# A change to a kernel

A Trainium2 kernel in raw Bass. Each change is traced through the code before it is run; then its result is given, and at the end why.

## The inputs

From the reference program:

~~~python
kernel_name = 'mk_adaln_ffn_d1_seqx_r2_b56b73'
~~~

The reference program's inputs, by name, type and shape:

~~~text
x: float32 [16, 512, 512]
fside_Bx1x1024x16_0: float32 [16, 1, 512, 16]
cond_1024: float32 [16, 512]
L0_cond_W: float32 [512, 512]
L0_cond_fc_bias: float32 [512]
L0_ffn_w_router: float32 [512, 16]
L0_ffn_b_router: float32 [16]
L0_ffn_w1: float32 [2048, 512]
L0_ffn_b1: float32 [2048]
L0_ffn_w2: float32 [512, 2048]
L0_ffn_b2: float32 [512]
~~~

## The kernel

This version passes the check below. Parts that the changes do not touch are left out, as marked.

~~~python
from contextlib import ExitStack
import concourse.bass as bass
from concourse import mybir
P = 128
NB = 16
NTOK = 512
D = 512
NE = 16
KC = D // P
TOPK = 4
ROWS = NB * NTOK
TILE = 512
FULL = (ROWS * TOPK - NE * (TILE - 1) + TILE - 1) // TILE
HALF = TILE // 2
HALVES = (ROWS * TOPK - FULL * TILE + NE * (HALF - 1)) // HALF
NTILE = FULL + (HALVES + 1) // 2
SLOTS = 4 * NB
LAG = 28
RING = 12
LRING = RING * TILE
LREG = LRING + TILE // 2
W = D + 16
RANK = 16
SUM = 256
NSUM = ROWS // SUM
ZP = 6 * RANK
ZB = ZP + 2
WARM = 48
PRE = 46
LATE = 36
MORE = 39, 43, 55
EARLY = 12
AHEAD = EARLY + 8
ALU = mybir.AluOpType
ACT = mybir.ActivationFunctionType
AX = mybir.AxisListType
# ... lines 37 to 40 left out
LOWRANK_SCALE = 1.0 / (512 * 16)
HI, LO = 0, 1
def unlocked_by(j):
    return (j + 19) // 4 - 1 if j < FULL else NB
def chunks(j):
    return 2 if j == NTILE - 1 and HALVES % 2 == 1 else 4
def experts(j):
    return 1 if j < FULL else chunks(j) // 2
def x_buffer(s):
    return s if s < 4 else s % 2
def x_in(s):
    return 16 if s < 4 else 16 * ((s - 4) // 2 + 2)
def row_buffer(b):
    return b % 3 if b < 6 else b % 2
def rows_sent(b):
    return 64 * sum(row_buffer(i) == row_buffer(b) for i in range(b + 1))
def rows_before(b):
    return max((i for i in range(b) if row_buffer(i) == row_buffer(b)), default=None)
def result_buffers():
    used, at = [], {}
    for j in range(NTILE):
        n = 2 if j < LATE else 3 if j < MORE[0] or j >= MORE[2] else 4 if j < MORE[1] else 5
        used.append(min(range(n), key=lambda k: (at.get(k, -1), k)))
        at[used[-1]] = j
    return used
RESULT_BUFFER = result_buffers()
def result_buffer(j):
    return RESULT_BUFFER[j]
def results_sent(j):
    return 16 * sum(chunks(i) for i in range(j + 1) if result_buffer(i) == result_buffer(j))
def results_before(j):
    return max((i for i in range(j) if result_buffer(i) == result_buffer(j)), default=None)
def turn_counts():
    batch, tile, n, taken = {}, {}, 0, []
    for s in range(LAG + NTILE):
        if 1 <= s <= SLOTS:
            batch[s - 1] = n
            taken.append(None)
            n += 1
        if 0 <= s - LAG + 1 < NTILE:
            for c in range(chunks(s - LAG + 1)):
                tile[s - LAG + 1, c] = n
                taken.append(len(tile))
                n += 1
    return batch, tile, taken
TURN_BATCH, TURN_TILE, TAKEN = turn_counts()
def rows_in(j):
    return sum(16 * (experts(i) + 1) for i in range(j % 2, j + 1, 2))
def per_half(j):
    return sum(experts(i) for i in range(j + 1))
def adaln_ffn(nc, xT, xrow, fvT, fuT, cond, fc, wT, wrT, br, w1T, b1T, w2T, b2R, outT):
    with ExitStack() as ctx:
        def sb(name, shape, dt):
            return ctx.enter_context(nc.sbuf_tensor(name, shape, dt))
        def sem(name):
            return ctx.enter_context(nc.semaphore(name))
        xg = nc.dram_tensor("xg", (LREG * NE, W), F32, kind="Internal").ap()
        yt = nc.dram_tensor("yt", (ROWS * TOPK, D), F32, kind="Internal").ap()
        table = nc.dram_tensor("table", (P, 8), I32, kind="Internal").ap()
        gbd = nc.dram_tensor("gbd", (NB, D), F32, kind="Internal").ap()
# ... lines 101 to 136 left out
        lim = sb("lim", [P, NE], F32)
        ix = sb("ix", [P, 3, 4, TOPK], I32)
        thr = sb("thr", [NE, NE], F32)
        cmp = sb("cmp", [NE, NE], F32)
# ... lines 141 to 148 left out
        order = sb("order", [P, 2], I32)
        above = sb("above", [P, 4, TOPK - 1], F32)
        kth = sb("kth", [P, 4], F32)
        idd = sb("idd", [P, 4], F32)
# ... lines 153 to 155 left out
        lay = [ctx.enter_context(nc.psum_tensor(f"lay{c}", [P, 512], F32)) for c in range(2)]
        trn = [ctx.enter_context(nc.psum_tensor(f"trn{c}", [P, 512], F32)) for c in range(2)]
        hid = ctx.enter_context(nc.psum_tensor("hid", [P, 512], F32))
        rps = ctx.enter_context(nc.psum_tensor("rps", [P, 512], F32))
        yps = [ctx.enter_context(nc.psum_tensor(f"yps{c}", [P, 512], F32)) for c in range(2)]
# ... lines 161 to 173 left out
        w1x = (w1c, w2c)
        grows = [grow[:, n, :, :] for n in range(2)]
        grows.append(ys[:, :, :, :].rearrange("p n c d -> p (n c d)")[:, 8 * D - 4 * W:].rearrange("p (q w) -> p q w", w=W))
        growis = [g.bitcast(I32) for g in grows]
        yss = (ys[:, 0, :, :], ys[:, 1, :, :], stx, grow[:, 0, :, 0:D], grow[:, 1, :, 0:D])
        b2f = fu
# ... lines 180 to 189 left out
        s_fv, s_fu, s_c, s_br, s_gb, s_ws, s_t0, s_tb, s_pad, s_b2 = (
            sem(n) for n in ("s_fv", "s_fu", "s_c", "s_br", "s_gb", "s_ws", "s_t0", "s_tb", "s_pad", "s_b2"))
        s_sc = [[sem(f"s_sc_{n}_{q}") for q in range(4)] for n in range(3)]
        s_y = [sem(f"s_y_{n}") for n in range(5)]
        s_yin = [sem(f"s_yin_{n}") for n in range(len(yin))]
# ... lines 195 to 209 left out
        block = ctx.enter_context(nc.Block())
        @block.sync
        def _(sp):
            def load_x(s):
                if s >= 4:
                    sp.wait_ge(v_xl, s - 3 if s < 6 else s - 1)
                sp.dma_start(stx[:, x_buffer(s), :], xT[s]).then_inc(s_x[x_buffer(s)], 16)
            def load_v(b):
                if b > 0:
                    sp.wait_ge(v_v, b)
                sp.dma_start(fv[:, :, :], fvT[b]).then_inc(s_fv, 16)
            def load_u(b):
                if b > 0:
                    sp.wait_ge(v_u, b)
                if b > 1:
                    sp.wait_ge(p_lt, b - 1)
                sp.dma_start(fu[0:ZP, :], fuT[b]).then_inc(s_fu, 16)
                sp.dma_start(fu[ZP:ZB, :], gbd[b:b + 1, :].broadcast_to([2, D])).then_inc(s_fu, 16)
            load_v(0)
            for s in range(4):
                load_x(s)
            for k in range(KC):
                sp.dma_start(wst[:, k, :], wT[k]).then_inc(s_w[k], 16)
            sp.dma_start(fu[0:ZP, :], fuT[0]).then_inc(s_fu, 16)
            load_v(1)
            sp.wait_ge(s_gb, 16)
            sp.dma_start(fu[ZP:ZB, :], gbd[0:1, :].broadcast_to([2, D])).then_inc(s_fu, 16)
            load_x(4)
            load_x(5)
            sp.wait_ge(v_c, 2)
            for dst, src in ((brc[0:NE, :], br), (wrz[:, :, 0:NE], wrT), (b1c[:, :], b1T)):
                sp.dma_start(dst, src).then_inc(s_br, 16)
            sp.wait_ge(g_z, 5)
            sp.dma_start(table, tzero[:, :, :].rearrange("p h f -> p (h f)")).then_inc(s_t0, 16)
            r = [sp.alloc_register(f"r_sp{n}") for n in range(4)]
            def load_tile(j):
                b = unlocked_by(j)
                if j >= FULL:
                    sp.wait_ge(s_tb, 16 * (NB + 2))
                    b = NB - 1
                else:
                    sp.wait_ge(s_tb, 16 * (b + 1))
                n, size = (experts(j), HALF) if j >= FULL else (1, TILE)
                at = []
                for h in range(n):
                    sp.reg_load(r[2 * (j % 2) + h], table[j:j + 1, 4 * h + 1:4 * h + 2])
                    at.append(sp.snap(r[2 * (j % 2) + h], min_val=0, max_val=LREG * NE - size))
                for i in range(b + 1):
                    if i + 3 > b or i == 5:
                        for q in range(4):
                            sp.wait_ge(s_sc[row_buffer(i)][q], rows_sent(i))
                if j >= FULL:
                    sp.wait_ge(s_pad, 16 * NE)
                if j < 2:
                    sp.wait_ge(v_wl, KC)
                else:
                    sp.wait_ge(p_tn, TURN_TILE[j - 2, 3] + 1)
                    sp.wait_ge(v_id, j - 1)
                    sp.wait_ge(v_w1, per_half(j - 2))
                for h in range(n):
                    sp.dma_start(gr[:, j % 2, size // P * h:size // P * (h + 1), :], xg[bass.DynSlice(at[h], size), :].rearrange(
                        "(p c) d -> p c d", p=P)).then_inc(s_gr[j % 2], 16)
                sp.dma_start(tabi[:, j % 2, :, :].rearrange("p h f -> p (h f)"),
                             table[j:j + 1, :].broadcast_to([P, 8])).then_inc(s_gr[j % 2], 16)
            def load_sum(i):
                n = len(xin)
                if i >= n:
                    sp.wait_ge(v_sum, 2 * (i - n) + 2)
                sp.dma_start(xin[i % n], xrow[i * SUM:(i + 1) * SUM, :].rearrange(
                    "(p h) d -> p h d", p=P)).then_inc(s_xr[i % n], 16)
            def load_parts(i):
                sp.dma_start(yin[i % len(yin)], yt[i * SUM * TOPK:(i + 1) * SUM * TOPK, :].rearrange(
                    "(p r) d -> p r d", p=P)).then_inc(s_yin[i % len(yin)], 16)
            for s in range(LAG + NTILE):
                b, q = divmod(s, 4)
                j = s - LAG
                if s + 6 < SLOTS:
                    load_x(s + 6)
                if q == 2 and b + 1 < NB:
                    load_u(b + 1)
                if q == 2 and b + 2 < NB:
                    load_v(b + 2)
                if 2 <= s < 2 + NE:
                    sp.dma_start(w1f[:, s - 2, :], w1T[s - 2]).then_inc(s_ws, 16)
                    sp.dma_start(w2f[:, s - 2, :], w2T[s - 2]).then_inc(s_ws, 16)
                if LAG <= s < LAG + 3 * NE and (s - LAG) % 3 == 0:
                    e = (s - LAG) // 3
                    sp.dma_start(xg[e * LREG:e * LREG + HALF, :],
                                 xrow.rearrange("r d -> (r d)")[0:HALF * W].rearrange("(r d) -> r d", d=W)
                                 ).then_inc(s_pad, 16)
                if 0 <= j + 2 < NTILE:
                    load_tile(j + 2)
                if s == SLOTS + 16:
                    sp.wait_ge(p_tn, TURN_BATCH[SLOTS - 1] + 1)
                    sp.wait_ge(v_ix, NB)
                    sp.wait_ge(v_p2, NE)
                    sp.wait_ge(v_w2, PRE)
                    sp.wait_ge(p_lt, NB)
                    sp.wait_ge(v_u, NB)
                    sp.dma_start(b2f[:, :], b2R).then_inc(s_b2, 16)
                if s == SLOTS + 16 + 8:
                    for n in (3, 4):
                        sp.wait_ge(s_y[n], results_sent(max(i for i in range(NTILE) if result_buffer(i) == n)))
                if SLOTS + 16 <= s < SLOTS + 16 + EARLY:
                    load_sum(s - SLOTS - 16)
            for n, j in enumerate((NTILE - 2, NTILE - 1)):
                sp.wait_ge(p_tn, TURN_TILE[j, chunks(j) - 1] + 1)
                sp.wait_ge(v_id, j + 1)
                for m in range(2):
                    load_sum(EARLY + 2 * n + m)
            sp.wait_ge(v_w1, per_half(NTILE - 1))
            for i in range(EARLY + 4, len(xin)):
                load_sum(i)
            sp.wait_ge(p_y, 4 * NTILE - 4 + chunks(NTILE - 1))
            for j in range(NTILE - 3, NTILE):
                sp.wait_ge(s_y[result_buffer(j)], results_sent(j))
            def load_last(h):
                sp.dma_start(yin[(NSUM - 1) % len(yin)][:, 4 * h:4 * h + 4, :],
                             yt[(NSUM - 1) * SUM * TOPK:NSUM * SUM * TOPK, :].rearrange(
                                 "(p r) d -> p r d", p=P)[:, 4 * h:4 * h + 4, :]).then_inc(s_last[h], 16)
            for i in range(len(yin)):
                load_parts(i)
            for i in range(NSUM - 1):
                sp.wait_ge(v_sum, 2 * i + 2)
                if i + len(yin) < NSUM - 1:
                    load_parts(i + len(yin))
                elif i + len(yin) == NSUM - 1:
                    for h in range(2):
                        load_last(h)
                sp.dma_start(outT[i * SUM:(i + 1) * SUM, :].rearrange("(p h) d -> p h d", p=P),
                             ys[:, i // 2 % 2, i % 2 * 2:i % 2 * 2 + 2, :]).then_inc(s_out[i % 4], 16)
                if i + len(xin) < NSUM:
                    load_sum(i + len(xin))
            i = NSUM - 1
            for h in range(2):
                sp.wait_ge(v_sum, 2 * i + 2 * h + 2)
                sp.dma_start(outT[i * SUM:(i + 1) * SUM, :].rearrange("(p h) d -> p h d", p=P)[:, h, :],
                             ys[:, i // 2 % 2, i % 2 * 2 + h, :]).then_inc(s_last[h], 16)
            for h in range(2):
                sp.wait_ge(s_last[h], 32)
            for n in range(4):
                sp.wait_ge(s_out[n], 16 * ((NSUM - 1 - n + 3) // 4))
        @block.gpsimd
        def _(pool):
            pool.memset(idf[:, :], 0.0).then_inc(g_z, 1)
            pool.memset(upper[:, :], 0.0).then_inc(g_z, 1)
            pool.memset(base[:, :], 0.0).then_inc(g_z, 1)
            pool.memset(tzero[:, :, 0:2], 0).then_inc(g_z, 1)
            pool.memset(tzero[:, :, 2:4], HALF).then_inc(g_z, 1)
            pool.wait_ge(g_z, 5)
            pool.affine_select(out=idf[:, :], in_=idf[:, :], compare_op=ALU.not_equal, fill=1.0, base=0,
                               pattern=[[-1, P]], channel_multiplier=1).then_inc(g_id, 1)
            pool.affine_select(out=upper[:, :], in_=upper[:, :], compare_op=ALU.is_ge, fill=1.0, base=0,
                               pattern=[[-1, P]], channel_multiplier=1).then_inc(g_up, 1)
            for p, each, first in ((0, LRING, 0), (32, HALF, HALF), (64, 0, 1)):
                pool.wait_ge(g_up, 1 + p // 32)
                pool.iota(base[p:p + 1, :], [[each, NE]], base=first, channel_multiplier=0,
                          allow_small_or_imprecise_dtypes=True).then_inc(g_up, 1)
            pool.wait_ge(g_up, 4)
            pool.iota(tokid[:, :], [[TOPK * P, SLOTS]], base=0, channel_multiplier=TOPK).then_inc(g_tok, 1)
            pool.iota(thr[:, :], [[TILE, NE]], base=TILE, channel_multiplier=0,
                      allow_small_or_imprecise_dtypes=True).then_inc(g_k, 1)
            pool.iota(spare[:, :], [[0, 1]], base=96, channel_multiplier=1,
                      allow_small_or_imprecise_dtypes=True).then_inc(g_k, 1)
            pool.iota(ebase[:, :], [[0, 1]], base=HALF, channel_multiplier=LREG,
                      allow_small_or_imprecise_dtypes=True).then_inc(g_k, 1)
            pool.iota(tval[:, :, 0], [[0, 2]], base=0, channel_multiplier=1).then_inc(g_k, 1)
            pool.memset(tval[:, :, 1:4], 0).then_inc(g_k, 1)
            pool.iota(twice[:, :], [[0, 1]], base=2 * 96, channel_multiplier=2,
                      allow_small_or_imprecise_dtypes=True).then_inc(g_k, 1)
            pool.iota(hoff[:, :], [[HALF, 2]], base=0, channel_multiplier=0,
                      allow_small_or_imprecise_dtypes=True).then_inc(g_k, 1)
            pool.iota(lim[:, :], [[LREG, NE]], base=LREG, channel_multiplier=0,
                      allow_small_or_imprecise_dtypes=True).then_inc(g_k, 1)
            pool.iota(order[:, :], [[1, 2]], base=0, channel_multiplier=2).then_inc(g_k, 1)
            pool.memset(sumk[:, :], 0.0).then_inc(g_s, 1)
            for k in range(KC):
                pool.wait_ge(g_s, k + 1)
                pool.affine_select(out=sumk[:, :], in_=sumk[:, :], compare_op=ALU.not_equal, fill=1.0, base=-2 * NE * k,
                                   pattern=[[-1, NE]], channel_multiplier=1).then_inc(g_s, 1)
            def place_rows(b, q):
                pool.wait_ge(v_ix, b + 1)
                j = 4 * (b - RING + 3) - 1
                if j >= 0:
                    pool.wait_ge(s_gr[j % 2], 32 * (j // 2 + 1))
                    pool.wait_ge(s_gr[1 - j % 2], 32 * ((j - 1) // 2 + 1))
                for k in range(TOPK):
                    pool.indirect_dma_start(
                        out=xg, out_offset=bass.IndirectOffsetOnAxis(ap=ix[:, row_buffer(b), q, k:k + 1], axis=0),
                        in_=grows[row_buffer(b)][:, q, :], in_offset=None).then_inc(s_sc[row_buffer(b)][q], 16)
            def place_tiles(n):
                pool.wait_ge(v_tb, n + 1)
                if n == 0:
                    pool.wait_ge(s_t0, 16)
                else:
                    pool.wait_ge(s_tb, 16 * n)
                if n < NB:
                    pool.indirect_dma_start(out=table, out_offset=bass.IndirectOffsetOnAxis(ap=tpos[:, 0:1], axis=0),
                                            in_=tval[:, :, :].rearrange("e h f -> e (h f)"),
                                            in_offset=None).then_inc(s_tb, 16)
                    return
                for h in range(2):
                    pool.indirect_dma_start(out=table.rearrange("r (h f) -> (r h) f", h=2),
                                            out_offset=bass.IndirectOffsetOnAxis(ap=thalf[:, h:h + 1], axis=0),
                                            in_=tval[:, h, :], in_offset=None).then_inc(s_tb, 16)
            def send(j, c):
                if c % 2 == 0:
                    pool.wait_ge(a_y, 2 * j + c // 2 + 1)
                else:
                    pool.wait_ge(v_y, 2 * j + c // 2 + 1)
                pool.indirect_dma_start(
                    out=yt, out_offset=bass.IndirectOffsetOnAxis(ap=ids[:, j % 8, c:c + 1], axis=0),
                    in_=yss[result_buffer(j)][:, c, :], in_offset=None, bounds_check=ROWS * TOPK - 1,
                    oob_is_err=False).then_inc(s_y[result_buffer(j)], 16)
            for s in range(LAG + NTILE + 2):
                b, q = divmod(s, 4)
                j = s - LAG - 2
                first = s <= LAG + 2 or SLOTS + 3 <= s
                if 0 <= s - 7 < SLOTS and first:
                    place_rows((s - 7) // 4, (s - 7) % 4)
                if 0 <= j < NTILE:
                    for c in range(chunks(j)):
                        send(j, c)
                if 0 <= s - 7 < SLOTS and not first:
                    place_rows((s - 7) // 4, (s - 7) % 4)
                if q == 0 and 2 <= b <= NB:
                    place_tiles(b - 2)
                if s == 4 * (NB + 1) + 1:
                    place_tiles(NB - 1)
                if s == 4 * (NB + 1) + 4:
                    place_tiles(NB)
        @block.scalar
        def _(act):
            r = [act.alloc_register(f"r_act{n}") for n in range(6)]
            def split_w(k):
                act.wait_ge(s_w[k], 16)
                act.activation(wls[:, k, HI, :], wst[:, k, :], ACT.Copy).then_inc(a_wh, 1)
            def split_x(s):
                b, q = divmod(s, 4)
                act.wait_ge(s_x[x_buffer(s)], x_in(s))
                if b >= 2:
                    act.wait_ge(p_w, 4 * (b - 1))
                act.activation(xs[:, b % 2, :, HI, q * P:(q + 1) * P],
                               stx[:, x_buffer(s), :].rearrange("p (k t) -> p k t", k=KC), ACT.Copy).then_inc(a_xh, 1)
            def split_v(b):
                act.wait_ge(s_fv, 16 * (b + 1))
                if b > 0:
                    act.wait_ge(p_z, b)
                act.activation(vw[:, :, :, HI, :], fv[:, :, :].unsqueeze(2).broadcast_to([P, KC, 3, RANK]),
                               ACT.Copy).then_inc(a_v, 1)
            def split_u(b):
                act.wait_ge(s_fu, 32 * (b + 1))
                if b > 0:
                    act.wait_ge(p_w, 4 * b)
                act.activation(uw[:, :], fu[0:ZB, :], ACT.Copy).then_inc(a_u, 1)
            def split_z(b):
                act.wait_ge(p_z, b + 1)
                if b > 0:
                    act.wait_ge(p_w, 4 * b)
                act.activation(zs[0:ZP, :], hid[0:ZP, :], ACT.Copy, scale=LOWRANK_SCALE).then_inc(a_z, 1)
            def gelu(s):
                b, q = divmod(s, 4)
                if rows_before(b) is not None:
                    act.wait_ge(s_sc[row_buffer(b)][q], rows_sent(rows_before(b)))
                act.wait_ge(p_w, s + 1)
                act.activation(grows[row_buffer(b)][:, q, 0:D], lay[s % 2][:, :], ACT.Gelu).then_inc(a_gel, 1)
            def take_batch(s):
                n, h = TURN_BATCH[s], s % 2
                act.wait_ge(p_tn, n + 1)
                if s >= 2:
                    act.wait_ge(p_r, s // 2)
                else:
                    act.wait_ge(v_xl, 4)
                act.activation(gs[:, :, h * P:(h + 1) * P], trn[n % 2][:, :].rearrange("p (k t) -> p k t", k=KC),
                               ACT.Copy).then_inc(a_tn, 1)
            def take_tile(j, c):
                n = TURN_TILE[j, c]
                act.wait_ge(p_tn, n + 1)
                if j > 0:
                    act.wait_ge(p_f1, j)
                act.activation(gsb[:, :, HI, c * P:(c + 1) * P],
                               trn[n % 2][:, :].rearrange("p (k t) -> p k t", k=KC), ACT.Copy).then_inc(a_tn, 1)
            def split_w1(j, h):
                if j == 0:
                    act.wait_ge(s_ws, 32 * NE)
                act.wait_ge(s_gr[j % 2], rows_in(j))
                if j > 0:
                    act.wait_ge(p_f1, j)
                if h == 1:
                    act.wait_ge(p_y, 4 * PRE)
                act.reg_load(r[2 * (j % 3) + h], tabi[0:1, j % 2, h, 0:1])
                e = act.snap(r[2 * (j % 3) + h], min_val=0, max_val=NE - 1)
                act.activation(w1x[h][:, HI, :], w1f[:, bass.DynSlice(e, 1), :].rearrange("p a d -> p (a d)"),
                               ACT.Copy).then_inc(a_w1, 1)
                return e
            def presplit_w2(e):
                act.wait_ge(p_w, SLOTS)
                act.activation(w2h[:, e, :], w2f[:, e, :], ACT.Copy).then_inc(a_p2, 1)
            def hidden(j, e):
                act.wait_ge(p_f1, j + 1)
                if j > 0:
                    act.wait_ge(v_hl, j)
                n = TILE if j < FULL else HALF
                for h in range(len(e)):
                    act.activation(hv[:, h * n:(h + 1) * n], hid[:, h * n:(h + 1) * n], ACT.Relu,
                                   bias=b1c[:, bass.DynSlice(e[h], 1)]).then_inc(a_hv, 1)
            def split_hidden(j):
                act.wait_ge(a_hv, per_half(j))
                if j > 0:
                    act.wait_ge(p_y, 4 * j)
                n = chunks(j) * P
                act.activation(hh[:, 0:n], hv[:, 0:n], ACT.Copy).then_inc(a_hh, 1)
            def split_w2(j, e):
                if j > 0:
                    act.wait_ge(p_y, 4 * j)
                act.activation(w2c[:, HI, :], w2f[:, bass.DynSlice(e, 1), :].rearrange("p a d -> p (a d)"),
                               ACT.Copy).then_inc(a_w2, 1)
            def result(j, c):
                n = 2 * j + c // 2
                act.wait_ge(p_y, 4 * j + c + 1)
                if results_before(j) is not None:
                    act.wait_ge(s_y[result_buffer(j)], results_sent(results_before(j)))
                elif result_buffer(j) == 2:
                    act.wait_ge(v_xl, SLOTS)
                    act.wait_ge(p_r, SLOTS // 2)
                elif result_buffer(j) > 2:
                    b = NB - 5 + result_buffer(j)
                    for q in range(4):
                        act.wait_ge(s_sc[row_buffer(b)][q], rows_sent(b))
                if j == 1:
                    for q in range(4):
                        act.wait_ge(s_sc[2][q], rows_sent(5))
                act.activation(yss[result_buffer(j)][:, c, :], yps[c % 2][:, :], ACT.Copy).then_inc(a_y, 1)
            for dst, src in ((gb, cond), (fcr, fc)):
                act.dma_start(dst, src).then_inc(s_c, 16)
            split_v(0)
            act.wait_ge(v_one, 1)
            act.activation(zs[ZP:ZB, :], hv[ZP:ZB, :], ACT.Copy).then_inc(a_one, 1)
            act.wait_ge(v_gb, 1)
            act.dma_start(gbd, gb).then_inc(s_gb, 16)
            for s in range(4):
                split_x(s)
            for k in range(KC):
                split_w(k)
            split_z(0)
            split_u(0)
            expert = {}
            for s in range(LAG + NTILE + 1):
                b, q = divmod(s, 4)
                j = s - LAG
                if q == 0 and 1 <= b < NB:
                    split_z(b)
                if s + 4 < SLOTS:
                    split_x(s + 4)
                if q == 1 and b + 1 < NB:
                    split_v(b + 1)
                if 0 <= j - 1 < PRE:
                    split_w2(j - 1, expert[j - 1][0])
                if q == 2 and 1 <= b <= NB:
                    if b == 1:
                        act.wait_ge(v_c, 3)
                    act.activation(warm[:, :], ones[:, 0:1], ACT.Exp)
                    act.wait_ge(v_sub, b)
                    act.activation(lexp[:, :, :], lsub[:, :, :], ACT.Exp).then_inc(a_exp, 1)
                if s < SLOTS:
                    gelu(s)
                if s == 1:
                    act.wait_ge(s_br, 48)
                if 1 <= s <= SLOTS:
                    take_batch(s - 1)
                if 0 <= j < NTILE:
                    hidden(j, expert[j])
                if 0 <= j + 1 < NTILE:
                    expert[j + 1] = []
                for c in range(4):
                    if 0 <= j + 1 < NTILE and c < chunks(j + 1):
                        take_tile(j + 1, c)
                    if 0 <= j - 1 and c % 2 == 0 and c < chunks(j - 1):
                        result(j - 1, c)
                    if 0 <= j + 1 < NTILE and c - 2 + experts(j + 1) in (0, 1) and c < 2:
                        expert[j + 1].append(split_w1(j + 1, c - 2 + experts(j + 1)))
                if q == 3 and b + 1 < NB:
                    split_u(b + 1)
                if 0 <= j < NTILE:
                    split_hidden(j)
                if SLOTS + 2 <= s < SLOTS + 2 + NE // 2:
                    for e in range(2):
                        presplit_w2(2 * (s - SLOTS - 2) + e)
        @block.vector
        def _(dve):
            chain = [0]
            def step(ins):
                chain[0] += 1
                ins.then_inc(v_k, 1)
                dve.wait_ge(v_k, chain[0])
            def four(make):
                for q in range(4):
                    chain[0] += 1
                    make(q).then_inc(v_k, 1)
                dve.wait_ge(v_k, chain[0])
            r = [dve.alloc_register(f"r_dve{n}") for n in range(6)]
            def split_w(k):
                dve.wait_ge(a_wh, k + 1)
                dve.tensor_tensor(wls[:, k, LO, :], wst[:, k, :], wls[:, k, HI, :].bitcast(F32),
                                  ALU.subtract).then_inc(v_wl, 1)
            def split_x(s):
                b, q = divmod(s, 4)
                cols = slice(q * P, (q + 1) * P)
                dve.wait_ge(a_xh, s + 1)
                dve.tensor_tensor(xs[:, b % 2, :, LO, cols], stx[:, x_buffer(s), :].rearrange("p (k t) -> p k t", k=KC),
                                  xs[:, b % 2, :, HI, cols].bitcast(F32), ALU.subtract).then_inc(v_xl, 1)
            def split_v(b):
                dve.wait_ge(a_v, b + 1)
                dve.tensor_tensor(vw[:, :, :, LO, :], fv[:, :, :].unsqueeze(2).broadcast_to([P, KC, 3, RANK]),
                                  vw[:, :, :, HI, :].bitcast(F32), ALU.subtract).then_inc(v_v, 1)
            def split_u(b):
                dve.wait_ge(a_u, b + 1)
                dve.tensor_tensor(uw[64:ZB - 1, :], fu[64:ZB - 1, :], uw[64:ZB - 1, :].bitcast(F32),
                                  ALU.subtract).then_inc(v_u, 1)
            def split_z(b):
                dve.wait_ge(a_z, b + 1)
                dve.scalar_tensor_tensor(zs[32:64, :], hid[32:64, :], LOWRANK_SCALE, zs[32:64, :].bitcast(F32),
                                         ALU.mult, ALU.subtract).then_inc(v_z, 1)
            def take_tile(j, c):
                n = TURN_TILE[j, c]
                dve.wait_ge(a_tn, n + 1)
                dve.tensor_tensor(gsb[:, :, LO, c * P:(c + 1) * P],
                                  trn[n % 2][:, :].rearrange("p (k t) -> p k t", k=KC),
                                  gsb[:, :, HI, c * P:(c + 1) * P].bitcast(F32), ALU.subtract).then_inc(v_tn, 1)
            def take_ids(j):
                dve.wait_ge(s_gr[j % 2], rows_in(j))
                if j >= 8:
                    dve.wait_ge(s_y[result_buffer(j - 8)], results_sent(j - 8))
                last = tabi[:, j % 2, :, 3:4].unsqueeze(2).broadcast_to([P, 2, 2, TOPK - 1])
                step(dve.tensor_tensor(above[:, :, :].rearrange("p (h c) k -> p h c k", h=2),
                                       gri[:, j % 2, :, D + 1:D + 4].rearrange("p (h c) k -> p h c k", h=2),
# ... lines 646 to 652 left out
                step(dve.tensor_tensor(skip[:, :].rearrange("p (h c) -> p h c", h=2),
                                       order[:, :].unsqueeze(1).broadcast_to([P, 2, 2]),
                                       tabi[:, j % 2, :, 2:3].broadcast_to([P, 2, 2]), ALU.is_lt))
                dve.scalar_tensor_tensor(ids[:, j % 8, :], skip[:, :], float(TOPK * ROWS), idd[:, :],
                                         ALU.mult, ALU.max).then_inc(v_id, 1)
            def logits(b):
                dve.wait_ge(p_r, 2 * b + 2)
                if b > 0:
                    dve.wait_ge(p_lt, b)
                dve.tensor_scalar(lgT, rps[:, :], brc[:, 0:1], None, ALU.add).then_inc(v_lg, 1)
            def choose(b):
                lgs = rps[:, 256:256 + 4 * NE].rearrange("p (q e) -> p q e", q=4)
                dve.wait_ge(p_lt, b + 1)
                step(dve.tensor_reduce(lmax[:, :], lgs, AX.X, ALU.max))
                dve.tensor_tensor(lsub[:, :, :], lgs, lmax[:, :].unsqueeze(2).broadcast_to([P, 4, NE]),
                                  ALU.subtract).then_inc(v_sub, 1)
            def choose_rest(b):
# ... lines 670 to 674 left out
                four(lambda q: dve.max(top[:, q, :], prob[:, q, 0:NE]))
                step(dve.memset(top[:, :, TOPK:8], -1.0))
                four(lambda q: dve.match_replace(rep[:, q, :], top[:, q, :], prob[:, q, :], -2.0))
                if b > 0:
                    dve.wait_ge(p_rk, b)
                dve.tensor_scalar(keep[:, :, :], rep[:, :, 0:NE], -1.5, None, ALU.is_lt).then_inc(v_keep, 1)
                dve.wait_ge(v_keep, b + 1)
                dve.tensor_reduce(msum[:, :], keep[:, :, :].rearrange("p q e -> p e q"), AX.X,
                                  ALU.add).then_inc(v_ms, 1)
            def place(b):
# ... lines 685 to 696 left out
                if b == 0:
                    dve.wait_ge(g_tok, 1)
                if rows_before(b) is not None:
                    for q in range(4):
                        dve.wait_ge(s_sc[row_buffer(b)][q], rows_sent(rows_before(b)))
                step(dve.tensor_copy(growis[row_buffer(b)][:, :, D], tokid[:, 4 * b:4 * b + 4]))
                step(dve.tensor_scalar(growis[row_buffer(b)][:, :, D + 1:D + 4], stop8[:, :, 0:TOPK - 1], -1.0, None, ALU.add))
                dve.tensor_scalar(ix[:, row_buffer(b), :, :], stop8[:, :, 0:TOPK], -1.0, None, ALU.add).then_inc(v_ix, 1)
            def full_tiles(b):
                dve.wait_ge(p_cnt, b + 1)
                dve.tensor_copy(cnt[:, :], rps[0:NE, 450:451]).then_inc(v_cnt, 1)
                dve.wait_ge(v_cnt, b + 1)
                step(dve.tensor_scalar(cmp[:, :], thr[:, :], cnt[:, 0:1], None, ALU.is_le))
                step(dve.tensor_reduce(fnew[:, :], cmp[:, :], AX.X, ALU.add))
                step(dve.tensor_tensor(isnew[:, :], fnew[:, :], fold[:, :], ALU.subtract))
                step(dve.tensor_copy(tpair[:, 0:1], fold[:, :]))
                dve.tensor_copy(tpair[:, 1:2], isnew[:, :]).then_inc(v_ta, 1)
            def partial_tiles():
                step(dve.scalar_tensor_tensor(cnt[:, :], fold[:, :], -float(TILE), cnt[:, :], ALU.mult, ALU.add))
                step(dve.tensor_scalar(isnew[:, :], cnt[:, :], 0.5, None, ALU.is_gt))
                step(dve.tensor_scalar(tsec[:, :], cnt[:, :], HALF + 0.5, None, ALU.is_gt))
                step(dve.tensor_tensor(tnum[:, :], isnew[:, :], tsec[:, :], ALU.add))
                step(dve.tensor_scalar(tpair[:, 0:1], fold[:, :], 2.0, None, ALU.mult))
                dve.tensor_copy(tpair[:, 1:2], tnum[:, :]).then_inc(v_ta, 1)
            def list_ends(n):
                if n == 0:
                    dve.wait_ge(g_k, 9)
                else:
                    dve.wait_ge(s_tb, 16 * n)
                step(dve.tensor_scalar(tover[:, :], fold[:, :], RING - 0.5, -float(LRING), ALU.is_gt, ALU.mult))
                step(dve.scalar_tensor_tensor(tover[:, :], fold[:, :], float(TILE), tover[:, :], ALU.mult, ALU.add))
                step(dve.tensor_tensor(tover[:, :], tover[:, :], ebase[:, :], ALU.add))
            def tile_rows(n):
                dve.wait_ge(p_pos, n + 1)
                list_ends(n)
                step(dve.tensor_tensor(tdif[:, :], rps[0:NE, 452:453], spare[:, :], ALU.subtract))
                step(dve.scalar_tensor_tensor(tpos[:, :], tdif[:, :], isnew[:, 0:1], spare[:, :], ALU.mult, ALU.add))
                step(dve.tensor_tensor(tval[:, :, 1], tover[:, 0:1].broadcast_to([NE, 2]), hoff[:, :], ALU.add))
                step(dve.tensor_scalar(tval[:, :, 3], tover[:, 0:1].broadcast_to([NE, 2]), float(TILE - 1), None, ALU.add))
                dve.tensor_copy(fold[:, :], fnew[:, :]).then_inc(v_tb, 1)
                dve.wait_ge(v_tb, n + 1)
            def half_rows():
# ... lines 739 to 742 left out
                step(dve.scalar_tensor_tensor(tdif[:, :], tdif[:, :], tsec[:, 0:1], twice[:, :], ALU.mult, ALU.add))
                step(dve.tensor_scalar(thalf[:, 1:2], tdif[:, :], 1.0, None, ALU.add))
                step(dve.scalar_tensor_tensor(tskip[:, :], tnum[:, :], float(HALF), cnt[:, :], ALU.mult, ALU.subtract))
                step(dve.tensor_copy(tval[:, 0, 2:3], tskip[:, :]))
                step(dve.tensor_tensor(tskip[:, :], tover[:, :], tskip[:, :], ALU.subtract))
                step(dve.tensor_tensor(tover[:, :], tover[:, :], cnt[:, :], ALU.add))
                step(dve.tensor_copy(tval[:, 0, 1:2], tskip[:, :]))
                step(dve.tensor_scalar(tval[:, 0, 3:4], tskip[:, :], float(HALF - 1), None, ALU.add))
                step(dve.tensor_scalar(tval[:, 1, 1:2], tover[:, :], -float(HALF), None, ALU.add))
                dve.tensor_scalar(tval[:, 1, 3:4], tover[:, :], -1.0, None, ALU.add).then_inc(v_tb, 1)
            def split_w1(j, h):
                if j == 0:
                    dve.wait_ge(s_ws, 32 * NE)
                dve.wait_ge(s_gr[j % 2], rows_in(j))
                dve.reg_load(r[2 * (j % 3) + h], tabi[0:1, j % 2, h, 0:1])
                e = dve.snap(r[2 * (j % 3) + h], min_val=0, max_val=NE - 1)
                dve.wait_ge(a_w1, per_half(j - 1) + h + 1)
                dve.tensor_tensor(w1x[h][:, LO, :], w1f[:, bass.DynSlice(e, 1), :].rearrange("p a d -> p (a d)"),
                                  w1x[h][:, HI, :].bitcast(F32), ALU.subtract).then_inc(v_w1, 1)
                return e
            def presplit_w2(e):
                dve.wait_ge(p_w, SLOTS)
                dve.wait_ge(a_p2, e + 1)
                dve.tensor_tensor(w2l[:, e, :], w2f[:, e, :], w2h[:, e, :].bitcast(F32), ALU.subtract).then_inc(v_p2, 1)
            def split_w2(j, e):
                dve.wait_ge(a_w2, j + 1)
                dve.tensor_tensor(w2c[:, LO, :], w2f[:, bass.DynSlice(e, 1), :].rearrange("p a d -> p (a d)"),
                                  w2c[:, HI, :].bitcast(F32), ALU.subtract).then_inc(v_w2, 1)
            def hidden(j):
                dve.wait_ge(a_hh, j + 1)
                n = chunks(j) * P
                dve.tensor_tensor(hl[:, 0:n], hv[:, 0:n], hh[:, 0:n].bitcast(F32), ALU.subtract).then_inc(v_hl, 1)
            def result(j, c):
                dve.wait_ge(p_y, 4 * j + c + 1)
                if results_before(j) is not None:
                    dve.wait_ge(s_y[result_buffer(j)], results_sent(results_before(j)))
                elif result_buffer(j) == 2:
                    dve.wait_ge(a_xh, SLOTS)
                    dve.wait_ge(p_r, SLOTS // 2)
                elif result_buffer(j) > 2:
                    b = NB - 5 + result_buffer(j)
                    for q in range(4):
                        dve.wait_ge(s_sc[row_buffer(b)][q], rows_sent(b))
                if j == 1 or (j == 0 and c == 3):
                    for q in range(4):
                        dve.wait_ge(s_sc[2][q], rows_sent(5))
                dve.tensor_copy(yss[result_buffer(j)][:, c, :], yps[c % 2][:, :]).then_inc(v_y, 1)
            def with_bias(i):
                dve.wait_ge(s_xr[i % len(xin)], 16 * (i // len(xin) + 1))
                x = xin[i % len(xin)]
                chain[0] += 1
                dve.tensor_tensor(x, x, b2f[:, :].unsqueeze(1).broadcast_to([P, 2, D]), ALU.add).then_inc(v_k, 1)
# ... lines 795 to 810 left out
            def total_last(h):
                i = NSUM - 1
                x, y, pair = xin[i % len(xin)][:, h, :], yin[i % len(yin)], two[:, 2 * h:2 * h + 2, :]
                dve.wait_ge(s_last[h], 16)
                dve.wait_ge(v_sum, 2 * i + 2 * h)
                step(dve.tensor_tensor(pair, y[:, 4 * h:4 * h + 2, :], y[:, 4 * h + 2:4 * h + 4, :], ALU.add))
                dve.tensor_tensor(x, x, pair[:, 0, :], ALU.add).then_inc(v_sum, 1)
                dve.wait_ge(v_sum, 2 * i + 2 * h + 1)
                if h == 0:
                    dve.wait_ge(s_out[i % 4], 16 * (i // 4))
                dve.tensor_tensor(ys[:, i // 2 % 2, i % 2 * 2 + h, :], x, pair[:, 1, :], ALU.add).then_inc(v_sum, 1)
# ... lines 822 to 826 left out
            dve.memset(grow[:, :, :, D:W], 0.0).then_inc(v_c, 1)
            dve.memset(grows[2][:, :, D:W], 0.0).then_inc(v_c, 1)
            dve.memset(hv[ZP:P, :], 1.0).then_inc(v_one, 1)
            step(dve.memset(prob[:, :, :], -1.0))
# ... lines 831 to 839 left out
            expert = {}
            for s in range(LAG + NTILE + 1):
                b, q = divmod(s, 4)
                j = s - LAG
                if q == 0 and 1 <= b < NB:
                    split_z(b)
# ... lines 846 to 853 left out
                if 0 <= j - 1 < PRE:
                    split_w2(j - 1, expert[j - 1][0])
                if 0 <= j + 1 < NTILE:
                    take_ids(j + 1)
                if q == 2 and 1 <= b <= NB:
# ... lines 859 to 871 left out
                if q == 1 and 1 <= b <= NB:
                    logits(b - 1)
                if 0 <= j + 1 < NTILE:
                    expert[j + 1] = []
                for c in range(4):
                    if 0 <= j + 1 < NTILE and c < chunks(j + 1):
                        take_tile(j + 1, c)
                    if 0 <= j - 1 and c % 2 == 1 and c < chunks(j - 1):
                        result(j - 1, c)
                    if 0 <= j + 1 < NTILE and c - 2 + experts(j + 1) in (0, 1) and c < 2:
                        expert[j + 1].append(split_w1(j + 1, c - 2 + experts(j + 1)))
                if q == 3 and b + 1 < NB:
                    split_u(b + 1)
                if 0 <= j < NTILE:
                    hidden(j)
                if SLOTS + 2 <= s < SLOTS + 2 + NE // 2:
# ... lines 888 to 904 left out
        def _(pe):
            def lowrank_in(b):
                pe.wait_ge(v_v, b + 1)
                j = 4 * b - LAG
                if j > 0:
                    pe.wait_ge(a_hv, j)
# ... lines 911 to 934 left out
            def wait_taken(n):
                if n >= 0 and TAKEN[n] is None:
                    pe.wait_ge(a_tn, n + 1)
                elif n >= 0:
                    pe.wait_ge(v_tn, TAKEN[n])
            def turn_batch(s):
                b, q = divmod(s, 4)
                n = TURN_BATCH[s]
                pe.wait_ge(a_gel, s + 1)
                wait_taken(n - 2)
                for k in range(KC):
                    last = pe.transpose(trn[n % 2][:, k * P:(k + 1) * P], grows[row_buffer(b)][:, q, k * P:(k + 1) * P],
                                        idf[:, :])
                last.then_inc(p_tn, 1)
# ... lines 949 to 961 left out
            def turn_logits(b):
                pe.wait_ge(v_lg, b + 1)
                pe.wait_ge(g_s, KC + 1)
                for q in range(4):
                    last = pe.matmul(rps[:, 256 + q * NE:256 + (q + 1) * NE], lgT[:, q * P:(q + 1) * P], sumk[:, :],
                                     start=True, stop=True)
                last.then_inc(p_lt, 1)
# ... lines 969 to 981 left out
            def counts(b):
                pe.wait_ge(v_macc, b + 1)
                pe.matmul(rps[0:NE, 450:451], macc[:, :], ones[:, 0:1], start=True, stop=True).then_inc(p_cnt, 1)
            def positions(n):
                pe.wait_ge(v_ta, n + 1)
                if n > 0:
                    pe.wait_ge(v_tb, n)
                pe.matmul(rps[0:NE, 452:453], ones[0:NE, 0:NE], tpair[:, 0:1], start=True, stop=False)
                pe.matmul(rps[0:NE, 452:453], upper[0:NE, 0:NE], tpair[:, 1:2], start=False,
                          stop=True).then_inc(p_pos, 1)
# ... lines 992 to 1007 left out
            def ffn1(j):
                pe.wait_ge(v_w1, per_half(j))
                pe.wait_ge(a_tn, TURN_TILE[j, chunks(j) - 1] + 1)
                if j > 0:
                    pe.wait_ge(a_hv, per_half(j - 1))
                pe.wait_ge(v_z, min((j + LAG) // 4 + 1, NB))
                n = TILE if j < FULL else HALF
                parts = [slice(h * n, (h + 1) * n) for h in range(experts(j))]
                for h, cols in enumerate(parts):
                    for k in range(KC):
                        for a in (HI, LO):
                            pe.matmul(hid[:, cols], w1x[h][:, a, k * P:(k + 1) * P], gsb[:, k, HI, cols],
                                      start=(h == 0 and k == 0 and a == HI), stop=False)
                pe.wait_ge(v_tn, TAKEN[TURN_TILE[j, chunks(j) - 1]])
                for h, cols in enumerate(parts):
                    for k in range(KC):
# ... lines 1024 to 1026 left out
            def second(j, c):
                if j < PRE:
                    return w2c[:, HI, :], w2c[:, LO, :]
                e = expert[j][c // 2 if j >= FULL else 0]
                return [w[:, bass.DynSlice(e, 1), :].rearrange("p a d -> p (a d)") for w in (w2h, w2l)]
            def ffn2(j, c):
                if c == 0:
# ... lines 1034 to 1048 left out
            for _ in range(WARM):
                pe.matmul(yps[1][:, 0:P], ones[:, :], ones[:, :], start=True, stop=True)
            for s in range(LAG + NTILE + 1):
                b, q = divmod(s, 4)
                j = s - LAG
                if s < SLOTS:
                    if q == 0:
# ... lines 1056 to 1063 left out
                if q == 3 and 1 <= b < NB:
                    counts(b - 1)
                if 0 <= j < NTILE:
                    ffn1(j)
                for c in range(4):
                    if 0 <= j + 1 < NTILE and c < chunks(j + 1):
                        turn_tile(j + 1, c)
                    if 0 <= j - 1 and c < chunks(j - 1):
                        ffn2(j - 1, c)
                if s == 4 * NB + 3:
# ... lines 1074 to 1082 left out
def kernel(**inputs):
# ... lines 1084 to 1088 left out
    def lay(v):
        return _np.ascontiguousarray(v)
    f = a["fside_Bx1x1024x16_0"][:, 0]
    arrays = {
        "xT": lay(a["x"].reshape(64, 128, 4, 128).transpose(0, 3, 2, 1).reshape(64, 128, 512)),
        "xrow": lay(a["x"].reshape(8192, 512)),
        "fvT": lay(f.reshape(16, 4, 128, 16).transpose(0, 2, 1, 3)),
        "fuT": lay(_np.broadcast_to(f.transpose(0, 2, 1)[:, None], (16, 6, 16, 512)).reshape(16, 96, 512)),
        "cond": lay(a["cond_1024"].reshape(16, 512)),
        "fc": lay(_np.broadcast_to(a["L0_cond_fc_bias"].reshape(1, 512), (16, 512))),
# ... lines 1099 to 1107 left out
    args = [nc.dram_tensor(n, v.shape, _mybir.dt.from_np(v.dtype), kind="ExternalInput").ap()
            for n, v in arrays.items()]
    args.append(nc.dram_tensor("outT", (8192, 512), _mybir.dt.float32, kind="ExternalOutput").ap())
# ... lines 1111 to 1114 left out
~~~

## The check

Each version is built for the chip and then run in the instruction-level simulator with its race detector on. The run must end, and the outputs must be finite and agree with the reference within bounds. A version can fail by a data race, a semaphore race, a deadlock, NaN or inf, wrong values, a read of memory that it has not written, or a refusal by the build. The simulator fills memory that was never written with NaN and refuses most reads of bytes that still belong to an earlier tile. The race detector takes semaphore waits and drains, with what follows from them, as order. Queue order serves between TensorE's matmuls and transposes, except in the row-tile case below; on another engine it does not order a compute instruction's write after an earlier compute instruction's read, whatever the distance. It also counts as data races, when nothing orders them, two engines on one PSUM bank and 32-partition quadrant, reads included; two matmuls from different row tiles of one tiling mode into one bank and quadrant; and two Pool instructions in which different Q7 cores both read or both write the same 16 partitions, the cores being counted from each operand's start partition. A wait on an engine's compute instruction covers its earlier compute instructions. Most reads of SBUF or PSUM bytes last written under another tensor's name are refused, padding included.

## Change 1, to the kernel above

~~~diff
--- before.py
+++ after.py
@@ -387,16 +387,16 @@
                 pool.wait_ge(g_s, k + 1)
                 pool.affine_select(out=sumk[:, :], in_=sumk[:, :], compare_op=ALU.not_equal, fill=1.0, base=-2 * NE * k,
                                    pattern=[[-1, NE]], channel_multiplier=1).then_inc(g_s, 1)
-            def place_rows(b, q):
+            def rows_chosen(b):
                 pool.wait_ge(v_ix, b + 1)
                 j = 4 * (b - RING + 3) - 1
                 if j >= 0:
                     pool.wait_ge(s_gr[j % 2], 32 * (j // 2 + 1))
                     pool.wait_ge(s_gr[1 - j % 2], 32 * ((j - 1) // 2 + 1))
-                for k in range(TOPK):
-                    pool.indirect_dma_start(
-                        out=xg, out_offset=bass.IndirectOffsetOnAxis(ap=ix[:, row_buffer(b), q, k:k + 1], axis=0),
-                        in_=grows[row_buffer(b)][:, q, :], in_offset=None).then_inc(s_sc[row_buffer(b)][q], 16)
+            def place_row(b, q, k):
+                pool.indirect_dma_start(
+                    out=xg, out_offset=bass.IndirectOffsetOnAxis(ap=ix[:, row_buffer(b), q, k:k + 1], axis=0),
+                    in_=grows[row_buffer(b)][:, q, :], in_offset=None).then_inc(s_sc[row_buffer(b)][q], 16)
             def place_tiles(n):
                 pool.wait_ge(v_tb, n + 1)
                 if n == 0:
@@ -425,13 +425,16 @@
                 b, q = divmod(s, 4)
                 j = s - LAG - 2
                 first = s <= LAG + 2 or SLOTS + 3 <= s
-                if 0 <= s - 7 < SLOTS and first:
-                    place_rows((s - 7) // 4, (s - 7) % 4)
-                if 0 <= j < NTILE:
-                    for c in range(chunks(j)):
+                if 0 <= s - 7 < SLOTS:
+                    rows_chosen((s - 7) // 4)
+                    for k in range(TOPK):
+                        if first:
+                            place_row((s - 7) // 4, (s - 7) % 4, k)
+                for c in range(TOPK):
+                    if 0 <= j < NTILE and c < chunks(j):
                         send(j, c)
-                if 0 <= s - 7 < SLOTS and not first:
-                    place_rows((s - 7) // 4, (s - 7) % 4)
+                    if 0 <= s - 7 < SLOTS and not first:
+                        place_row((s - 7) // 4, (s - 7) % 4, c)
                 if q == 0 and 2 <= b <= NB:
                     place_tiles(b - 2)
                 if s == 4 * (NB + 1) + 1:
~~~

### Trace

1. Hunks, in diff order.
- Hunk 1 splits `place_rows(b, q)` into `rows_chosen(b)`, holding the waits on `v_ix`, `s_gr[0]` and `s_gr[1]`, and `place_row(b, q, k)`, one indirect DMA from `grows[row_buffer(b)]` to `xg` by `ix`, adding 16 to `s_sc[row_buffer(b)][q]`.
- Hunk 2 reorders the Pool loop. `rows_chosen` comes first in every step. If `first`, four `place_row` calls precede the sends. Otherwise send c and row c alternate. The sends touch `yss`, `ids`, `yt`, `s_y`. No tensor, shape or semaphore is new.

2. Counts and operands. At s=7 the batch is 0 and q 0; k runs 0 to 3, giving four DMAs, 64 on `s_sc[0][0]`. At s=40, (40-7)=33 gives batch 8, q 1; `first` is false because 31 <= 40 <= 66, so c runs 0 to 3 and `place_row(8, 1, c)` runs four times. At s=70 the value is 63, batch 15, q 3, with `first` true: four again. `rows_sent` counts 64 per batch, so every total is kept. `range(TOPK)` is 4, and `c < chunks(j)` keeps the two-chunk last tile at two sends. Each of the DMAs has the operands it had before.

3. The `first` steps. For s <= 30 and s >= 67 the instruction order is unchanged: waits, four rows, sends. Only s = 31 to 66 changes, with batches 6 to 14 and tiles 1 to 36.

4. Question: can `place_row` now run ahead of an order that the earlier sends supplied? In the old order, rows followed all four sends, whose last wait was `v_y >= 2*j + 2`. Now row 0 follows only the first send's `a_y` wait. What row 0 needs is its source, its index and its destination.
- Index and id columns: `place` ends with `ix[...]` and `.then_inc(v_ix, 1)`, preceded by `step` calls on the columns; `rows_chosen` waits `v_ix >= b + 1`.
- Columns 0 to D come from `gelu`. PE transposes them after `a_gel`, ACT takes them, the routing matmuls raise `p_r`, and `logits` waits `p_r >= 2*b + 2` on DVE ahead of the choice. So `v_ix` carries that order by what follows from semaphore waits.
- Destination: the ring slots in `xg` may be reused only after tile loads. The two `s_gr` waits remain in front of row 0.
The sends supplied none of these; this closes on `rows_chosen`.

5. Question: do interleaved DMAs conflict? A send writes `yt`; a row writes `xg`. A send reads `yss`, a row reads `grows`. `yss[3]` and `yss[4]` alias `grow`, and `grows[2]` lies in `ys`. Result buffers 3 and 4 start no earlier than tile 39, whose results wait `s_sc` for batches 14 and 15. Batch 5, the last in `grows[2]`, is placed at s=27 to 30, outside the changed range, and the results of tiles 0 and 1 wait on `rows_sent(5)`. Completion of each DMA is tracked by its own `s_sc` or `s_y`; no consumer infers completion from Pool queue order. The Trainium skill's DMA page says DMAs of one engine are unordered and only the full completion count orders them, so the new issue order takes away no guarantee.

6. Question: can the moved wait deadlock? At s=31 Pool now waits `v_ix >= 7` before sending tile 1. ACT and DVE at their step 32 evaluate `result(3, c)`, which waits on tile 1's sends, as only two buffers exist below tile 36. If DVE ran `place(6)` after those results, a cycle would form. The call of `place` is left out, but printed lines bound it.

7. Bound. ACT step 32 runs `gelu(32)`, batch 8, q 0. `rows_before(8)` is 6, since `row_buffer(6)` and `row_buffer(8)` are both 0. So `gelu(32)` waits for batch 6, q 0 in `s_sc`, which needs `v_ix >= 7`. In ACT program order `take_tile(5, 0)` follows that gelu. DVE's step 32 `take_tile(5, 0)` waits `a_tn` for it and precedes `result(3, 1)`. Therefore, in the passing kernel, `place(6)` already precedes DVE's `take_tile(5, 0)` and depends on nothing ACT does after `gelu(32)`. `result(3, 0)` on ACT and `result(3, 1)` on DVE both come after those points. No cycle at s=31.

8. Middle and last trips. For batch b, Pool step 4b+7 sends tile 4b-23, and the next user is `result(4b-21, ...)` at step 4b+8, while `gelu(4b+8)` already forces `place(b)` before it. This holds for b = 6 to 13, where batch b+2 exists and shares a buffer. For b=14, s=63 sends tile 33, wanted by tile 35's result at step 64; no gelu remains to force the bound. The unrolled loop would have to schedule batch 14 differently from its predecessors for that bound to fail. The printed guards `q == 2 and 1 <= b <= NB` and `q == 1 and 1 <= b <= NB` treat batches 0 to 15 alike. The call itself is left out, so a small doubt stays. Steps 4b+8 to 4b+10 reuse the satisfied `v_ix` value.

9. `s_gr` waits moved ahead of sends. They begin at b=10: j=3, so `s_gr[1] >= 64` and `s_gr[0] >= 64`, at s=47, where tile 17 is sent. SP loads tile 3 at s=29. At b=14, j=19, loaded at SP step 45, while Pool sends tile 33 at s=63. The load of tile 19 waits `v_id >= 18`, `v_w1`, PE turns for tile 17 and batches up to unlocked_by(19) = 8. `take_ids` reaches back eight tiles in `s_y`. All lie far before tile 33's sends; no cycle.

10. Question: does a send delay rows enough to starve gelu? Previously all sends preceded row 0; now at most as many precede each row. Row k waits no longer than before. `place_tiles` still comes after both groups in the step.

11. Weighing. Totals, sources, destinations and semaphores are kept. The riskiest change is the `v_ix` wait ahead of tile 1's sends, closed by `act.wait_ge(s_sc[row_buffer(b)][q], rows_sent(rows_before(b)))` in `gelu`, which already requires placement before the next results. The remaining doubt is batch 14's hidden call site. The forecast is a pass.

Verdict before the run: it passes the check (chance of passing: 93 in 100).

### Result

The version passed the check. It also gave the right result on a Trainium2 chip.

## Why change 1 passed

A near version deadlocked:

~~~text
DeadlockException: Deadlock detected!
simulate(): machine quiescent with 11 timeline(s) still parked — deadlock:
  Core 0: DVE waits for PL, PL waits for DVE.
  Core 0: DVE is stuck at I-9844 (TensorCopy, kernel.py:788): s_sc_2_3 (Sem129) is 112 and must be >= 128. PL I-3110 (DMACopy, kernel.py:397) would add 16, but comes 3 instructions after I-3106, where PL is stuck.
  Core 0: PL is stuck at I-3106 (RegisterMove, just before kernel.py:420): v_y (Sem225) is 1 and must be >= 2. DVE I-9844 (TensorCopy, kernel.py:788) would add 1, but DVE is stuck at it; 141 more instructions would add to it.
[cut]
~~~

From that version to this one:

~~~diff
--- before.py
+++ after.py
@@ -425,10 +425,14 @@
                 b, q = divmod(s, 4)
                 j = s - LAG - 2
+                first = s <= LAG + 2 or SLOTS + 3 <= s
                 if 0 <= s - 7 < SLOTS:
                     rows_chosen((s - 7) // 4)
+                    for k in range(TOPK):
+                        if first:
+                            place_row((s - 7) // 4, (s - 7) % 4, k)
                 for c in range(TOPK):
                     if 0 <= j < NTILE and c < chunks(j):
                         send(j, c)
-                    if 0 <= s - 7 < SLOTS:
+                    if 0 <= s - 7 < SLOTS and not first:
                         place_row((s - 7) // 4, (s - 7) % 4, c)
                 if q == 0 and 2 <= b <= NB:
~~~

The easiest place to break is s = 30, where Pool sends tile 0 and places batch 5, q 3. `grows[2]` overlays `ys` from column 8·512 − 4·528 = 1984, so it takes the last 64 columns of tile 0's chunk 3. DVE's `if j == 1 or (j == 0 and c == 3):` therefore waits for `rows_sent(5)`, 128, on each `s_sc[2][q]`.

`send(0, 3)` waits for `v_y` of 2, which that same DVE copy supplies. All four rows must precede this send. `first = s <= LAG + 2 or ...` includes s = 30 and issues them ahead of every send, as the passing kernel did.

The near version lacked `first` and alternated there. Row 3 stood behind `send(0, 3)`. The message fits: `s_sc_2_3` is 112, that is 64 + 48, one row short; `v_y` is 1 of 2; Pool and DVE wait for each other. The rule comes from the code's waits and in-order issue, confirmed by the message.

From s = 31 to 66, `rows_chosen` now precedes the sends. For batches 6 to 13 the `gelu` wait on `rows_before` bounds it; for batch 14 the pass is the evidence. The near run does not isolate the upper limit, `SLOTS + 3`.

The trace in hindsight. The forecast was right. Steps 3 and 5 decided it: s <= 30 keeps its order and batch 5 ends at s = 30. Step 5 asked only about aliasing, and did not draw the cycle between `send(0, 3)`, the DVE copy and row 3; step 11 ranked the `v_ix` wait as riskiest instead.

Step 5 is false in "the results of tiles 0 and 1 wait on `rows_sent(5)`": in tile 0 only chunk 3, on DVE, waits; chunks 0 to 2 do not.

The recounts in steps 6 to 9 hold: v_ix 7, tile 4b−23, step 4b+8, `s_gr` 64. Step 4 leaned on the left-out router, and step 8 on the hidden call of `place` for batch 14; the pass settles that doubt for this run.

To carry over. When DMA issues on one queue are interleaved, check each boundary trip where buffers alias: an issue whose completion a producer waits for must not stand behind an issue that waits for that producer.
